# A change to a kernel

A Trainium2 kernel in Tile for eight cores. Each change is traced through the code before it is run; then its result is given, and at the end why.

## The inputs

From the reference program:

~~~python
kernel_name = 'mk_prb_d1_jaxref_r8_ba71ea'
~~~

The reference program's inputs, by name, type and shape, before any split over the cores:

~~~text
L0_attn_x: bfloat16 [4, 512, 256]
L0_attn_pre_norm_w: bfloat16 [256]
L0_attn_w_a: bfloat16 [256, 256]
L0_attn_w_i: bfloat16 [256, 256]
L0_attn_w_v: bfloat16 [256, 256]
L0_attn_out_proj_w: bfloat16 [256, 256]
L0_attn_decay_bias: bfloat16 [256]
L0_attn_ffn_norm_w: bfloat16 [256]
L0_attn_w_gate_up: bfloat16 [256, 2048]
L0_attn_w_down: bfloat16 [1024, 256]
L0_ffn_w_router: bfloat16 [256, 8]
L0_ffn_w_fc: bfloat16 [8, 256, 256]
L0_ffn_w_proj: bfloat16 [8, 256, 256]
~~~

## The kernel

This version passes the check below.

~~~python
import concourse.bass as bass
import concourse.tile as tile
from concourse import mybir
BF = mybir.dt.bfloat16
F32 = mybir.dt.float32
ALU = mybir.AluOpType
ACTF = mybir.ActivationFunctionType
ET = mybir.EngineType
def input_shard_spec():
    return {"L0_attn_x": (("core_a", "core_b"), "hbm", None)}
def kernel(tc, ins, outs):
    nc = tc.nc
    out = outs[0]
    x = ins["L0_attn_x"].rearrange("b (t p) c -> p (b t) c", p=128)
    groups = [list(range(8))]
    V, A, G, T = nc.vector, nc.scalar, nc.gpsimd, nc.tensor
    with (
        tc.sbuf_pool(name="w", bufs=1) as wp,
        tc.sbuf_pool(name="s", bufs=1) as sp,
        tc.sbuf_pool(name="r", bufs=8) as rp,
        tc.psum_pool(name="ps", bufs=6) as pp,
        tc.psum_pool(name="acc", bufs=1) as accp,
        tc.manual_schedule(engines={ET.PE, ET.DVE, ET.Activation}),
    ):
        def ps(dt=F32):
            if dt == F32:
                return pp.tile([128, 2, 256], F32, name="ps")
            return pp.tile([128, 4, 256], BF, name="ps")
        def sb(shape, dt, name):
            return sp.tile(shape, dt, name=name)
        x_sb = sb([128, 2, 256], BF, "x_sb")
        nc.sync.dma_start(x_sb[:], x)
        wr = wp.tile([128, 2, 8], BF, name="wr")
        vecs = sb([128, 3, 2], BF, "vecs")
        with nc.allow_non_contiguous_dma("small vectors"):
            nc.scalar.dma_start(vecs[:, 0, :], ins["L0_attn_pre_norm_w"].rearrange("(k p) -> p k", p=128))
            nc.scalar.dma_start(wr[:], ins["L0_ffn_w_router"].rearrange("(k p) e -> p k e", p=128))
            nc.scalar.dma_start(vecs[:, 1, :], ins["L0_attn_decay_bias"].rearrange("(k p) -> p k", p=128))
            nc.scalar.dma_start(vecs[:, 2, :], ins["L0_attn_ffn_norm_w"].rearrange("(k p) -> p k", p=128))
        w_aiv = wp.tile([128, 3, 2, 256], BF, name="w_aiv")
        for j, n in ((1, "L0_attn_w_i"), (0, "L0_attn_w_a"), (2, "L0_attn_w_v")):
            nc.sync.dma_start(w_aiv[:, j, :, :], ins[n].rearrange("(k p) d -> p k d", p=128))
        wfc = [wp.tile([128, 2, 2, 256], BF, name=f"wfc{q}") for q in range(4)]
        wpj = [wp.tile([128, 2, 2, 256], BF, name=f"wpj{q}") for q in range(4)]
        wo = wp.tile([128, 2, 256], BF, name="wo")
        wgu = [wp.tile([128, 2, 2, 512], BF, name=f"wgu{h}") for h in range(2)]
        wd = wp.tile([128, 8, 256], BF, name="wd")
        def ld_fc(q):
            nc.sync.dma_start(wfc[q][:], ins["L0_ffn_w_fc"][2 * q : 2 * q + 2].rearrange("e (k p) d -> p e k d", p=128))
        def ld_pj(q):
            nc.sync.dma_start(wpj[q][:], ins["L0_ffn_w_proj"][2 * q : 2 * q + 2].rearrange("e (k p) d -> p e k d", p=128))
        ld_fc(0); ld_fc(1); ld_fc(2); ld_pj(0)
        nc.sync.dma_start(wo[:], ins["L0_attn_out_proj_w"].rearrange("(k p) d -> p k d", p=128))
        ld_fc(3); ld_pj(1); ld_pj(2); ld_pj(3)
        gu = ins["L0_attn_w_gate_up"].rearrange("(k p) (g h c) -> p k g h c", p=128, g=2, h=2)
        for h in range(2):
            for k in range(2):
                nc.sync.dma_start(wgu[h][:, k], gu[:, k, :, h, :])
        nc.sync.dma_start(wd[:], ins["L0_attn_w_down"].rearrange("(k p) d -> p k d", p=128))
        pid = V.partition_id()
        dm = sb([128, 512], BF, "dm")
        V.memset(dm[:], 0.0)
        tiny = sb([128, 8], F32, "tiny")
        G.memset(tiny[:], 0.5)
        ones = sb([128, 128], BF, "ones")
        G.memset(ones[:], 1.0)
        ident = sb([128, 128], BF, "ident")
        G.affine_select(out=ident[:], in_=ones[:], compare_op=ALU.is_equal, fill=0.0, base=0, pattern=[[-1, 128]], channel_multiplier=1)
        eps6 = sb([128, 1], F32, "eps6")
        G.memset(eps6[:], 1e-6)
        onef = sb([128, 1], F32, "onef")
        G.memset(onef[:], 1.0)
        d1 = sb([128, 512], F32, "d1")
        G.memset(d1[:], 0.0)
        states = sb([128, 16, 2], F32, "states")
        G.memset(states[:], 0.0)
        qx = sb([128, 2, 4], F32, "qx")
        G.memset(qx[:], 1e-10)
        vf = sb([128, 3, 2], F32, "vf")
        G.tensor_copy(vf[:, 0:2], vecs[:, 0:2])
        A.activation(tiny[:, 0:1], tiny[:, 1:2], ACTF.Sqrt)
        def dummy(n):
            p = ps()
            for _ in range(n):
                T.matmul(p[:].rearrange("p m n -> p (m n)"), dm[:, 0:128], dm[:], start=True, stop=True)
        dummy(3)
        mv = sb([128, 2, 2], F32, "mv")
        sts = [sb([128, 6], F32, f"st{t}") for t in range(2)]
        for t in range(2):
            V.bn_stats(sts[t][:], x_sb[:, t, :])
        for t in range(2):
            V.bn_aggr(mv[:, t, :], sts[t][:])
        sd = sb([128, 2, 2], F32, "sd")
        rg = sb([128, 2, 2], F32, "rg")
        V.tensor_scalar(sd[:, 0, :], mv[:, :, 1], 1e-5, None, ALU.add)
        V.tensor_scalar(sd[:, 1, :], mv[:, :, 1], 1.0 + 1e-6, 1e-11, ALU.mult, ALU.add)
        def transposes(src):
            pt = ps(BF)
            for k in range(2):
                for t in range(2):
                    T.transpose(pt[:, k, t * 128 : t * 128 + 128], src[:, t, k * 128 : k * 128 + 128], ident[:])
            return pt
        ptx = transposes(x_sb)
        xT = sb([128, 2, 256], BF, "xT")
        for k in range(2):
            A.copy(xT[:, k, :], ptx[:, k, :])
        A.activation(sd[:], sd[:], ACTF.Sqrt)
        A.activation(tiny[:, 2:3], tiny[:, 1:2], ACTF.Sigmoid)
        V.reciprocal(rg[:], sd[:])
        hb = sb([128, 2, 256], BF, "hb")
        for t in range(2):
            V.tensor_scalar(hb[:, t, :], x_sb[:, t, :], mv[:, t, 0:1], rg[:, 1, t : t + 1], ALU.subtract, ALU.mult)
        xn = sb([128, 2, 256], F32, "xn")
        xs = sb([128, 2, 256], F32, "xs")
        nmr = sb([128, 2], F32, "nmr")
        pl = ps()
        for t in range(2):
            for k in range(2):
                T.matmul(pl[:, t, 0:8], xT[:, k, t * 128 : t * 128 + 128], wr[:, k, :], start=(k == 0), stop=(k == 1))
        for k in range(2):
            T.matmul(pl[:, 0, 16:24], ones[:], wr[:, k, :], start=(k == 0), stop=(k == 1))
        dummy(2)
        pth = transposes(hb)
        cs = sb([128, 8], F32, "cs")
        V.tensor_copy(cs[:], pl[:, 0, 16:24])
        lg = sb([128, 2, 8], F32, "lg")
        top = sb([128, 2, 8], F32, "top")
        nb = sb([128, 2], F32, "nb")
        r2x = sb([128, 2], F32, "r2x")
        wt = sb([128, 2, 8], BF, "wt")
        sg = sb([128, 2, 8], F32, "sg")
        for t in range(2):
            V.scalar_tensor_tensor(lg[:, t, :], cs[:], mv[:, t, 0:1], pl[:, t, 0:8], ALU.mult, ALU.subtract)
        hT = sb([128, 2, 256], BF, "hT")
        A.activation(hT[:, 1, :], pth[:, 1, :], ACTF.Copy, scale=vf[:, 0, 1:2])
        V.tensor_scalar(hT[:, 0, :], pth[:, 0, :], vf[:, 0, 0:1], None, ALU.mult)
        V.tensor_scalar(lg[:], lg[:], -1.0, None, ALU.mult)
        for t in range(2):
            V.max(top[:, t, :], lg[:, t, :])
        V.tensor_scalar(r2x[:], rg[:, 0, :], 2.0, None, ALU.mult)
        V.tensor_add(nb[:], top[:, :, 0], top[:, :, 1])
        V.scalar_tensor_tensor(nb[:], nb[:], -1.0, rg[:, 0, :], ALU.mult, ALU.mult)
        for t in range(2):
            A.activation(sg[:, t, :], lg[:, t, :], ACTF.Sigmoid, bias=nb[:, t : t + 1], scale=r2x[:, t : t + 1])
        def proj(j):
            p = ps()
            for m in range(2):
                for k in range(2):
                    T.matmul(p[:, m, :], w_aiv[:, j, k, m * 128 : m * 128 + 128], hT[:, k, :], start=(k == 0), stop=(k == 1))
            return p
        xnb = sb([128, 2, 256], BF, "xnb")
        for t in range(2):
            V.tensor_scalar(xnb[:, t, :], x_sb[:, t, :], mv[:, t, 0:1], rg[:, 0, t : t + 1], ALU.subtract, ALU.mult)
        pi = proj(1)
        pa = proj(0)
        pxn = transposes(xnb)
        pv = proj(2)
        ig = sb([128, 512], F32, "ig")
        a = sb([128, 512], F32, "a")
        ac = sb([128, 512], F32, "ac")
        sq = sb([128, 512], F32, "sq")
        A.activation(ig[:], pi[:].rearrange("p m n -> p (m n)"), ACTF.Sigmoid)
        msl = [slice(0, 256), slice(256, 512)]
        for m in range(2):
            A.activation(a[:, msl[m]], pa[:, m, :], ACTF.Sigmoid, bias=vf[:, 1, m : m + 1])
        A.activation(tiny[:, 3:4], tiny[:, 1:2], ACTF.Sqrt)
        for t in range(2):
            V.scalar_tensor_tensor(wt[:, t, :], lg[:, t, :], top[:, t, 1:2], sg[:, t, :], ALU.is_ge, ALU.mult)
        xnT = sb([128, 2, 256], BF, "xnT")
        for k in range(2):
            V.tensor_copy(xnT[:, k, :], pxn[:, k, :])
        d1s = d1[:].rearrange("p (c q) -> p c q", q=64)[:, :, 0]
        acs = ac[:].rearrange("p (c q) -> p c q", q=64)[:, :, 0]
        cp = sb([128, 512], F32, "cp")
        for m in range(2):
            V.tensor_scalar(ac[:, msl[m]], a[:, msl[m]], 1e-10, 1.0, ALU.max, ALU.min)
            G.tensor_mul(sq[:, msl[m]], ac[:, msl[m]], ac[:, msl[m]])
        V.tensor_scalar(d1s, acs, 1e10, None, ALU.mult)
        iv = sb([128, 512], F32, "iv")
        w1 = sb([128, 512], F32, "w1")
        u2 = sb([128, 512], F32, "u2")
        s = sb([128, 512], F32, "s")
        yl = sb([128, 2, 256], BF, "yl")
        mine = sb([128, 2], F32, "mine")
        for m in range(2):
            V.tensor_tensor_scan(cp[:, msl[m]], ac[:, msl[m]], d1[:, msl[m]], 0.0, ALU.mult, ALU.max)
            V.tensor_mul(iv[:, msl[m]], ig[:, msl[m]], pv[:, m, :])
            V.scalar_tensor_tensor(w1[:, msl[m]], cp[:, msl[m]], 1.0, iv[:, msl[m]], ALU.min, ALU.mult)
        for m in range(2):
            A.activation(s[:, msl[m]], sq[:, msl[m]], ACTF.Sqrt, bias=onef[:], scale=-1.0)
            V.scalar_tensor_tensor(u2[:, msl[m]], s[:, msl[m]], 1e-4, w1[:, msl[m]], ALU.max, ALU.mult)
            V.tensor_tensor_scan(yl[:, m, :], ac[:, msl[m]], u2[:, msl[m]], 0.0, ALU.mult, ALU.add)
        V.tensor_copy(mine[:], yl[:, :, 255])
        with tc.collective(replica_groups=groups, shared_outs=[states[:]], sems=1) as cc:
            (recv,) = cc.sems
            inc = cc.remote_dma_broadcast_einops(states[:, 0:8, :], mine[:], remote_sem=recv, repeat="R p f -> S p R f")
            cc.wait_inc(recv, inc, acquire=[states[:]])
        cpe = cp[:].rearrange("p (m j q) -> p m j q", m=2, q=64)
        tot = sb([128, 2, 4], F32, "tot")
        G.tensor_scalar(tot[:], cpe[:, :, :, 63], 1e-10, None, ALU.mult)
        for j in range(1, 4):
            G.tensor_mul(qx[:, :, j], qx[:, :, j - 1], tot[:, :, j - 1])
        P = sb([128, 2, 256], BF, "P")
        for m in range(2):
            G.tensor_mul(P[:, m, :].rearrange("p (j q) -> p j q", q=64), cpe[:, m], qx[:, m, :].unsqueeze(2).to_broadcast([128, 4, 64]))
        r = [None] * 8
        hw = [None] * 8
        wB = [None] * 4
        acc = [accp.tile([128, 256], F32, name=f"acc{t}") for t in range(2)]
        def fc(e):
            q, j = divmod(e, 2)
            ph = ps()
            for m in range(2):
                for k in range(2):
                    T.matmul(ph[:, m, :], wfc[q][:, j, k, m * 128 : m * 128 + 128], xnT[:, k, :], start=(k == 0), stop=(k == 1))
            r[e] = rp.tile([128, 2, 256], BF, name="r")
            A.activation(r[e][:], ph[:], ACTF.Relu)
        def wb(q):
            pw = ps()
            for e in range(2):
                for t in range(2):
                    T.matmul(pw[:, e, t * 128 : t * 128 + 128], wt[:, t, 2 * q + e : 2 * q + e + 1].to_broadcast([128, 128]), ident[:], start=True, stop=True)
            wB[q] = sb([128, 2, 256], BF, f"wB{q}")
            A.copy(wB[q][:], pw[:])
        def hmul(e, eng):
            q, j = divmod(e, 2)
            rw = rp.tile([128, 2, 256], BF, name="rw")
            eng.tensor_mul(rw[:], r[e][:], wB[q][:, j, :].unsqueeze(1).to_broadcast([128, 2, 256]))
            hw[e] = rp.tile([128, 2, 256], BF, name="hw")
            V.tensor_mul(hw[e][:], rw[:], r[e][:])
        def pj(e):
            q, j = divmod(e, 2)
            for t in range(2):
                for k in range(2):
                    T.matmul(acc[t][:], hw[e][:, k, t * 128 : t * 128 + 128], wpj[q][:, j, k, :], start=(e == 0 and k == 0), stop=False, skip_group_check=True)
        fc(0); wb(0); fc(1); fc(2); wb(1); fc(3)
        hmul(0, G); hmul(1, G)
        fc(4); wb(2)
        po = ps()
        for t in range(2):
            for k in range(2):
                T.matmul(po[:, t, :], yl[:, k, t * 128 : t * 128 + 128], wo[:, k, :], start=(t == 0 and k == 0), stop=False, skip_group_check=True)
        hmul(2, V); hmul(3, G)
        pj(0); fc(5); pj(1)
        s_in = sb([128, 2], F32, "s_in")
        idx = nc.s_assert_within(V.snap(pid + 8 - 9 * (pid % 2)), 0, 14)
        V.tensor_copy(s_in[:], states[:, bass.ds(idx, 1), :].rearrange("p a f -> p (a f)"))
        yc = sb([128, 2, 256], BF, "yc")
        for m in range(2):
            V.tensor_scalar(yc[:, m, :], P[:, m, :], s_in[:, m : m + 1], None, ALU.mult)
        for t in range(2):
            for k in range(2):
                T.matmul(po[:, t, :], yc[:, k, t * 128 : t * 128 + 128], wo[:, k, :], start=False, stop=(k == 1), skip_group_check=True)
        for t in range(2):
            G.tensor_scalar(xn[:, t, :], x_sb[:, t, :], mv[:, t, 0:1], None, ALU.subtract)
            G.tensor_scalar(xn[:, t, :], xn[:, t, :], rg[:, 0, t : t + 1], None, ALU.mult)
        x1 = sb([128, 2, 256], F32, "x1")
        h2 = sb([128, 2, 256], BF, "h2")
        xf = sb([128, 2, 256], F32, "xf")
        ssq = sb([128, 2], F32, "ssq")
        junk = sb([128, 2, 256], F32, "junk")
        r2 = sb([128, 2], F32, "r2")
        for t in range(2):
            V.tensor_add(x1[:, t, :], po[:, t, :], xn[:, t, :])
            A.activation(junk[:, t, :], x1[:, t, :], ACTF.Square, accum_out=ssq[:, t : t + 1])
        A.activation(ssq[:], ssq[:], ACTF.Sqrt, bias=eps6[:], scale=1.0 / 256)
        A.activation(tiny[:, 4:5], tiny[:, 1:2], ACTF.Silu)
        V.reciprocal(r2[:], ssq[:])
        for t in range(2):
            V.tensor_scalar(h2[:, t, :], x1[:, t, :], r2[:, t : t + 1], None, ALU.mult)
        G.tensor_copy(vf[:, 2], vecs[:, 2])
        G.tensor_add(xf[:], x1[:], x_sb[:])
        fc(6); wb(3)
        hmul(4, V)
        pj(2); fc(7)
        hmul(5, V)
        pj(3)
        pt2 = transposes(h2)
        h2T = sb([128, 2, 256], BF, "h2T")
        A.activation(h2T[:, 1, :], pt2[:, 1, :], ACTF.Copy, scale=vf[:, 2, 1:2])
        V.tensor_scalar(h2T[:, 0, :], pt2[:, 0, :], vf[:, 2, 0:1], None, ALU.mult)
        hmul(6, V); hmul(7, V)
        for e in range(4, 8):
            pj(e)
        acts = []
        for j in range(4):
            pg, pu = ps(), ps()
            for g, p in ((0, pg), (1, pu)):
                for m in range(2):
                    c0 = ((2 * j + m) % 4) * 128
                    for k in range(2):
                        T.matmul(p[:, m, :], wgu[j // 2][:, k, g, c0 : c0 + 128], h2T[:, k, :], start=(k == 0), stop=(k == 1))
            sl_ = rp.tile([128, 2, 256], BF, name="silu")
            A.activation(sl_[:], pg[:], ACTF.Silu)
            act = sb([128, 2, 256], BF, f"act{j}")
            V.tensor_mul(act[:], sl_[:], pu[:])
            acts.append(act)
        for t in range(2):
            for f in range(8):
                T.matmul(acc[t][:], acts[f // 2][:, f % 2, t * 128 : t * 128 + 128], wd[:, f, :], start=False, stop=(f == 7), skip_group_check=True)
            fin = sb([128, 256], BF, f"fin{t}")
            V.tensor_add(fin[:], acc[t][:], xf[:, t, :])
            every = sb([128, 8, 256], BF, f"every{t}")
            with tc.collective(replica_groups=groups, shared_outs=[every[:]], sems=1, stream=f"g{t}") as cc:
                (recv,) = cc.sems
                inc = cc.remote_dma_broadcast_einops(every[:], fin[:], remote_sem=recv, repeat="R p f -> S p R f")
                cc.wait_inc(recv, inc, acquire=[every[:]])
            nc.sync.dma_start(out.rearrange("b (h t p) c -> p t (b h) c", h=2, t=2)[:, t], every[:])
~~~

## The check

Each version is built for the chip and then run in the instruction-level simulator with its race detector on. The run must end, and the outputs must be finite and agree with the reference within bounds. A version can fail by a data race, a semaphore race, a deadlock, NaN or inf, wrong values, a read of memory that it has not written, or a refusal by the build. The simulator fills memory that was never written with NaN and refuses most reads of bytes that still belong to an earlier tile. Tile gives a tile its slot at its first write; tiles of one tag take their slots in the order in which the code first writes them, while other ready work may be reordered; a deadlock over slots is found when the kernel is built.

## Change 1, to the kernel above

~~~diff
--- before.py
+++ after.py
@@ -20,7 +20,7 @@
         tc.sbuf_pool(name="r", bufs=8) as rp,
         tc.psum_pool(name="ps", bufs=6) as pp,
         tc.psum_pool(name="acc", bufs=1) as accp,
-        tc.manual_schedule(engines={ET.PE, ET.DVE, ET.Activation}),
+        tc.manual_schedule(engines={ET.PE, ET.DVE, ET.Activation, ET.Pool}),
     ):
         def ps(dt=F32):
             if dt == F32:
@@ -33,12 +33,11 @@
         wr = wp.tile([128, 2, 8], BF, name="wr")
         vecs = sb([128, 3, 2], BF, "vecs")
         with nc.allow_non_contiguous_dma("small vectors"):
-            nc.scalar.dma_start(vecs[:, 0, :], ins["L0_attn_pre_norm_w"].rearrange("(k p) -> p k", p=128))
             nc.scalar.dma_start(wr[:], ins["L0_ffn_w_router"].rearrange("(k p) e -> p k e", p=128))
-            nc.scalar.dma_start(vecs[:, 1, :], ins["L0_attn_decay_bias"].rearrange("(k p) -> p k", p=128))
-            nc.scalar.dma_start(vecs[:, 2, :], ins["L0_attn_ffn_norm_w"].rearrange("(k p) -> p k", p=128))
+            for n, name in enumerate(("L0_attn_pre_norm_w", "L0_attn_decay_bias", "L0_attn_ffn_norm_w")):
+                G.dma_start(vecs[:, n, :], ins[name].rearrange("(k p) -> p k", p=128))
         w_aiv = wp.tile([128, 3, 2, 256], BF, name="w_aiv")
-        for j, n in ((1, "L0_attn_w_i"), (0, "L0_attn_w_a"), (2, "L0_attn_w_v")):
+        for j, n in ((0, "L0_attn_w_a"), (1, "L0_attn_w_i"), (2, "L0_attn_w_v")):
             nc.sync.dma_start(w_aiv[:, j, :, :], ins[n].rearrange("(k p) d -> p k d", p=128))
         wfc = [wp.tile([128, 2, 2, 256], BF, name=f"wfc{q}") for q in range(4)]
         wpj = [wp.tile([128, 2, 2, 256], BF, name=f"wpj{q}") for q in range(4)]
@@ -49,15 +48,14 @@
             nc.sync.dma_start(wfc[q][:], ins["L0_ffn_w_fc"][2 * q : 2 * q + 2].rearrange("e (k p) d -> p e k d", p=128))
         def ld_pj(q):
             nc.sync.dma_start(wpj[q][:], ins["L0_ffn_w_proj"][2 * q : 2 * q + 2].rearrange("e (k p) d -> p e k d", p=128))
-        ld_fc(0); ld_fc(1); ld_fc(2); ld_pj(0)
+        ld_fc(0); ld_fc(1); ld_fc(2); ld_pj(0); ld_fc(3)
         nc.sync.dma_start(wo[:], ins["L0_attn_out_proj_w"].rearrange("(k p) d -> p k d", p=128))
-        ld_fc(3); ld_pj(1); ld_pj(2); ld_pj(3)
+        ld_pj(1); ld_pj(2); ld_pj(3)
         gu = ins["L0_attn_w_gate_up"].rearrange("(k p) (g h c) -> p k g h c", p=128, g=2, h=2)
         for h in range(2):
             for k in range(2):
                 nc.sync.dma_start(wgu[h][:, k], gu[:, k, :, h, :])
         nc.sync.dma_start(wd[:], ins["L0_attn_w_down"].rearrange("(k p) d -> p k d", p=128))
-        pid = V.partition_id()
         dm = sb([128, 512], BF, "dm")
         V.memset(dm[:], 0.0)
         tiny = sb([128, 8], F32, "tiny")
@@ -72,18 +70,21 @@
         G.memset(onef[:], 1.0)
         d1 = sb([128, 512], F32, "d1")
         G.memset(d1[:], 0.0)
-        states = sb([128, 16, 2], F32, "states")
-        G.memset(states[:], 0.0)
+        states = sb([128, 8, 2], F32, "states")
         qx = sb([128, 2, 4], F32, "qx")
         G.memset(qx[:], 1e-10)
+        pick = sb([128, 16], F32, "pick")
+        G.memset(pick[:], 0.0)
+        pid = G.partition_id()
+        idx = nc.s_assert_within(G.snap(pid + 8 - 9 * (pid % 2)), 0, 14)
+        G.memset(pick[:, bass.ds(idx, 1)], 1.0)
         vf = sb([128, 3, 2], F32, "vf")
-        G.tensor_copy(vf[:, 0:2], vecs[:, 0:2])
         A.activation(tiny[:, 0:1], tiny[:, 1:2], ACTF.Sqrt)
-        def dummy(n):
+        def dummy(n, cols=512):
             p = ps()
             for _ in range(n):
-                T.matmul(p[:].rearrange("p m n -> p (m n)"), dm[:, 0:128], dm[:], start=True, stop=True)
-        dummy(3)
+                T.matmul(p[:].rearrange("p m n -> p (m n)")[:, 0:cols], dm[:, 0:128], dm[:, 0:cols], start=True, stop=True)
+        dummy(4)
         mv = sb([128, 2, 2], F32, "mv")
         sts = [sb([128, 6], F32, f"st{t}") for t in range(2)]
         for t in range(2):
@@ -92,90 +93,80 @@
             V.bn_aggr(mv[:, t, :], sts[t][:])
         sd = sb([128, 2, 2], F32, "sd")
         rg = sb([128, 2, 2], F32, "rg")
+        V.tensor_scalar(sd[:, 1, :], mv[:, :, 1], 1.0 + 1e-6, 1e-11, ALU.mult, ALU.add)
         V.tensor_scalar(sd[:, 0, :], mv[:, :, 1], 1e-5, None, ALU.add)
-        V.tensor_scalar(sd[:, 1, :], mv[:, :, 1], 1.0 + 1e-6, 1e-11, ALU.mult, ALU.add)
-        def transposes(src):
-            pt = ps(BF)
-            for k in range(2):
-                for t in range(2):
+        def transposes(src, pt=None, ts=range(2)):
+            pt = ps(BF) if pt is None else pt
+            for t in ts:
+                for k in range(2):
                     T.transpose(pt[:, k, t * 128 : t * 128 + 128], src[:, t, k * 128 : k * 128 + 128], ident[:])
             return pt
         ptx = transposes(x_sb)
         xT = sb([128, 2, 256], BF, "xT")
-        for k in range(2):
-            A.copy(xT[:, k, :], ptx[:, k, :])
+        A.copy(xT[:], ptx[:, 0:2, :])
+        dummy(3)
         A.activation(sd[:], sd[:], ACTF.Sqrt)
         A.activation(tiny[:, 2:3], tiny[:, 1:2], ACTF.Sigmoid)
         V.reciprocal(rg[:], sd[:])
         hb = sb([128, 2, 256], BF, "hb")
+        xnb = sb([128, 2, 256], BF, "xnb")
         for t in range(2):
             V.tensor_scalar(hb[:, t, :], x_sb[:, t, :], mv[:, t, 0:1], rg[:, 1, t : t + 1], ALU.subtract, ALU.mult)
-        xn = sb([128, 2, 256], F32, "xn")
-        xs = sb([128, 2, 256], F32, "xs")
-        nmr = sb([128, 2], F32, "nmr")
+        pth = transposes(hb, ts=(0,))
+        transposes(hb, pth, (1,))
+        G.tensor_copy(vf[:, 0:2], vecs[:, 0:2])
         pl = ps()
         for t in range(2):
             for k in range(2):
                 T.matmul(pl[:, t, 0:8], xT[:, k, t * 128 : t * 128 + 128], wr[:, k, :], start=(k == 0), stop=(k == 1))
         for k in range(2):
             T.matmul(pl[:, 0, 16:24], ones[:], wr[:, k, :], start=(k == 0), stop=(k == 1))
-        dummy(2)
-        pth = transposes(hb)
-        cs = sb([128, 8], F32, "cs")
-        V.tensor_copy(cs[:], pl[:, 0, 16:24])
+        hT = sb([128, 2, 256], BF, "hT")
+        for t in range(2):
+            V.tensor_scalar(xnb[:, t, :], x_sb[:, t, :], mv[:, t, 0:1], rg[:, 0, t : t + 1], ALU.subtract, ALU.mult)
+            if t == 0:
+                V.tensor_scalar(hT[:, 0, :], pth[:, 0, :], vf[:, 0, 0:1], None, ALU.mult)
+        A.activation(hT[:, 1, :], pth[:, 1, :], ACTF.Copy, scale=vf[:, 0, 1:2])
+        nmean = sb([128, 2], F32, "nmean")
+        G.tensor_scalar(nmean[:], mv[:, :, 0], -1.0, None, ALU.mult)
+        lr = sb([128, 2, 24], F32, "lr")
+        A.copy(lr[:], pl[:, :, 0:24])
         lg = sb([128, 2, 8], F32, "lg")
+        lg2 = sb([128, 2, 8], F32, "lg2")
         top = sb([128, 2, 8], F32, "top")
-        nb = sb([128, 2], F32, "nb")
-        r2x = sb([128, 2], F32, "r2x")
+        dv = sb([128, 2], F32, "dv")
+        w12 = sb([128, 3, 2], F32, "w12")
         wt = sb([128, 2, 8], BF, "wt")
-        sg = sb([128, 2, 8], F32, "sg")
-        for t in range(2):
-            V.scalar_tensor_tensor(lg[:, t, :], cs[:], mv[:, t, 0:1], pl[:, t, 0:8], ALU.mult, ALU.subtract)
-        hT = sb([128, 2, 256], BF, "hT")
-        A.activation(hT[:, 1, :], pth[:, 1, :], ACTF.Copy, scale=vf[:, 0, 1:2])
-        V.tensor_scalar(hT[:, 0, :], pth[:, 0, :], vf[:, 0, 0:1], None, ALU.mult)
-        V.tensor_scalar(lg[:], lg[:], -1.0, None, ALU.mult)
-        for t in range(2):
-            V.max(top[:, t, :], lg[:, t, :])
-        V.tensor_scalar(r2x[:], rg[:, 0, :], 2.0, None, ALU.mult)
-        V.tensor_add(nb[:], top[:, :, 0], top[:, :, 1])
-        V.scalar_tensor_tensor(nb[:], nb[:], -1.0, rg[:, 0, :], ALU.mult, ALU.mult)
-        for t in range(2):
-            A.activation(sg[:, t, :], lg[:, t, :], ACTF.Sigmoid, bias=nb[:, t : t + 1], scale=r2x[:, t : t + 1])
+        for t in range(2):
+            G.tensor_scalar(lg2[:, t, :], lr[:, 0, 16:24], nmean[:, t : t + 1], None, ALU.mult)
+        G.tensor_add(lg[:], lg2[:], lr[:, :, 0:8])
+        xn = sb([128, 2, 256], F32, "xn")
         def proj(j):
             p = ps()
             for m in range(2):
                 for k in range(2):
                     T.matmul(p[:, m, :], w_aiv[:, j, k, m * 128 : m * 128 + 128], hT[:, k, :], start=(k == 0), stop=(k == 1))
             return p
-        xnb = sb([128, 2, 256], BF, "xnb")
-        for t in range(2):
-            V.tensor_scalar(xnb[:, t, :], x_sb[:, t, :], mv[:, t, 0:1], rg[:, 0, t : t + 1], ALU.subtract, ALU.mult)
+        pxn = transposes(xnb)
+        pa = proj(0)
         pi = proj(1)
-        pa = proj(0)
-        pxn = transposes(xnb)
         pv = proj(2)
+        xnT = sb([128, 2, 256], BF, "xnT")
+        V.tensor_copy(xnT[:], pxn[:, 0:2, :])
+        for t in range(2):
+            V.max(top[:, t, :], lg[:, t, :])
         ig = sb([128, 512], F32, "ig")
         a = sb([128, 512], F32, "a")
         ac = sb([128, 512], F32, "ac")
         sq = sb([128, 512], F32, "sq")
+        msl = [slice(0, 256), slice(256, 512)]
+        for m in range(2):
+            A.activation(a[:, msl[m]], pa[:, m, :], ACTF.Sigmoid, bias=vf[:, 1, m : m + 1])
+        G.tensor_sub(dv[:], top[:, :, 0], top[:, :, 1])
+        G.tensor_mul(dv[:], dv[:], rg[:, 0, :])
+        A.activation(w12[:, 0, :], dv[:], ACTF.Sigmoid)
         A.activation(ig[:], pi[:].rearrange("p m n -> p (m n)"), ACTF.Sigmoid)
-        msl = [slice(0, 256), slice(256, 512)]
-        for m in range(2):
-            A.activation(a[:, msl[m]], pa[:, m, :], ACTF.Sigmoid, bias=vf[:, 1, m : m + 1])
         A.activation(tiny[:, 3:4], tiny[:, 1:2], ACTF.Sqrt)
-        for t in range(2):
-            V.scalar_tensor_tensor(wt[:, t, :], lg[:, t, :], top[:, t, 1:2], sg[:, t, :], ALU.is_ge, ALU.mult)
-        xnT = sb([128, 2, 256], BF, "xnT")
-        for k in range(2):
-            V.tensor_copy(xnT[:, k, :], pxn[:, k, :])
-        d1s = d1[:].rearrange("p (c q) -> p c q", q=64)[:, :, 0]
-        acs = ac[:].rearrange("p (c q) -> p c q", q=64)[:, :, 0]
-        cp = sb([128, 512], F32, "cp")
-        for m in range(2):
-            V.tensor_scalar(ac[:, msl[m]], a[:, msl[m]], 1e-10, 1.0, ALU.max, ALU.min)
-            G.tensor_mul(sq[:, msl[m]], ac[:, msl[m]], ac[:, msl[m]])
-        V.tensor_scalar(d1s, acs, 1e10, None, ALU.mult)
         iv = sb([128, 512], F32, "iv")
         w1 = sb([128, 512], F32, "w1")
         u2 = sb([128, 512], F32, "u2")
@@ -183,27 +174,31 @@
         yl = sb([128, 2, 256], BF, "yl")
         mine = sb([128, 2], F32, "mine")
         for m in range(2):
+            G.tensor_mul(sq[:, msl[m]], a[:, msl[m]], a[:, msl[m]])
+        G.tensor_scalar(w12[:, 1, :], w12[:, 0, :], -1.0, 1.0, ALU.mult, ALU.add)
+        G.tensor_sub(w12[:, 2, :], w12[:, 0, :], w12[:, 1, :])
+        for t in range(2):
+            G.tensor_scalar(lg2[:, t, :], lg[:, t, :], top[:, t, 1:2], w12[:, 1, t : t + 1], ALU.is_ge, ALU.mult)
+            G.tensor_scalar(lg[:, t, :], lg[:, t, :], top[:, t, 0:1], w12[:, 2, t : t + 1], ALU.is_ge, ALU.mult)
+        G.tensor_add(wt[:], lg[:], lg2[:])
+        d1v = d1[:].rearrange("p (c q) -> p c q", q=64)[:, :, 0]
+        acv = ac[:].rearrange("p (c q) -> p c q", q=64)[:, :, 0]
+        cp = sb([128, 512], F32, "cp")
+        for m in range(2):
+            V.tensor_scalar(ac[:, msl[m]], a[:, msl[m]], 1e-10, 1.0, ALU.max, ALU.min)
+            V.tensor_scalar(d1v[:, 4 * m : 4 * m + 4], acv[:, 4 * m : 4 * m + 4], 1e10, None, ALU.mult)
             V.tensor_tensor_scan(cp[:, msl[m]], ac[:, msl[m]], d1[:, msl[m]], 0.0, ALU.mult, ALU.max)
+        for m in range(2):
             V.tensor_mul(iv[:, msl[m]], ig[:, msl[m]], pv[:, m, :])
+        for m in range(2):
             V.scalar_tensor_tensor(w1[:, msl[m]], cp[:, msl[m]], 1.0, iv[:, msl[m]], ALU.min, ALU.mult)
         for m in range(2):
             A.activation(s[:, msl[m]], sq[:, msl[m]], ACTF.Sqrt, bias=onef[:], scale=-1.0)
             V.scalar_tensor_tensor(u2[:, msl[m]], s[:, msl[m]], 1e-4, w1[:, msl[m]], ALU.max, ALU.mult)
             V.tensor_tensor_scan(yl[:, m, :], ac[:, msl[m]], u2[:, msl[m]], 0.0, ALU.mult, ALU.add)
         V.tensor_copy(mine[:], yl[:, :, 255])
-        with tc.collective(replica_groups=groups, shared_outs=[states[:]], sems=1) as cc:
-            (recv,) = cc.sems
-            inc = cc.remote_dma_broadcast_einops(states[:, 0:8, :], mine[:], remote_sem=recv, repeat="R p f -> S p R f")
-            cc.wait_inc(recv, inc, acquire=[states[:]])
-        cpe = cp[:].rearrange("p (m j q) -> p m j q", m=2, q=64)
-        tot = sb([128, 2, 4], F32, "tot")
-        G.tensor_scalar(tot[:], cpe[:, :, :, 63], 1e-10, None, ALU.mult)
-        for j in range(1, 4):
-            G.tensor_mul(qx[:, :, j], qx[:, :, j - 1], tot[:, :, j - 1])
-        P = sb([128, 2, 256], BF, "P")
-        for m in range(2):
-            G.tensor_mul(P[:, m, :].rearrange("p (j q) -> p j q", q=64), cpe[:, m], qx[:, m, :].unsqueeze(2).to_broadcast([128, 4, 64]))
         r = [None] * 8
+        rw = [None] * 8
         hw = [None] * 8
         wB = [None] * 4
         acc = [accp.tile([128, 256], F32, name=f"acc{t}") for t in range(2)]
@@ -222,82 +217,97 @@
                     T.matmul(pw[:, e, t * 128 : t * 128 + 128], wt[:, t, 2 * q + e : 2 * q + e + 1].to_broadcast([128, 128]), ident[:], start=True, stop=True)
             wB[q] = sb([128, 2, 256], BF, f"wB{q}")
             A.copy(wB[q][:], pw[:])
-        def hmul(e, eng):
+        def rmul(e, eng):
             q, j = divmod(e, 2)
-            rw = rp.tile([128, 2, 256], BF, name="rw")
-            eng.tensor_mul(rw[:], r[e][:], wB[q][:, j, :].unsqueeze(1).to_broadcast([128, 2, 256]))
+            rw[e] = rp.tile([128, 2, 256], BF, name="rw")
+            eng.tensor_mul(rw[e][:], r[e][:], wB[q][:, j, :].unsqueeze(1).to_broadcast([128, 2, 256]))
+        def hmul(e):
             hw[e] = rp.tile([128, 2, 256], BF, name="hw")
-            V.tensor_mul(hw[e][:], rw[:], r[e][:])
-        def pj(e):
+            V.tensor_mul(hw[e][:], rw[e][:], r[e][:])
+        def pj(e, ts=range(2)):
             q, j = divmod(e, 2)
+            for t in ts:
+                for k in range(2):
+                    T.matmul(acc[t][:], hw[e][:, k, t * 128 : t * 128 + 128], wpj[q][:, j, k, :], start=(e == 0 and k == 0), stop=False, skip_group_check=True)
+        fc(0); wb(0); fc(1); fc(2); wb(1); fc(3); fc(4); wb(2)
+        for t in range(2):
+            G.tensor_scalar(xn[:, t, :], x_sb[:, t, :], mv[:, t, 0:1], rg[:, 0, t : t + 1], ALU.subtract, ALU.mult)
+        cpe = cp[:].rearrange("p (m j q) -> p m j q", m=2, q=64)
+        tot = sb([128, 2, 4], F32, "tot")
+        with tc.collective(replica_groups=groups, shared_outs=[states[:]], sems=1) as cc:
+            (recv,) = cc.sems
+            inc = cc.remote_dma_broadcast_einops(states[:], mine[:], remote_sem=recv, repeat="R p f -> S p R f")
+            G.tensor_scalar(tot[:], cpe[:, :, :, 63], 1e-10, None, ALU.mult)
+            for j in range(1, 4):
+                G.tensor_mul(qx[:, :, j], qx[:, :, j - 1], tot[:, :, j - 1])
+            P = sb([128, 2, 256], BF, "P")
+            for m in range(2):
+                G.tensor_mul(P[:, m, :].rearrange("p (j q) -> p j q", q=64), cpe[:, m], qx[:, m, :].unsqueeze(2).to_broadcast([128, 4, 64]))
+            po = ps()
             for t in range(2):
                 for k in range(2):
-                    T.matmul(acc[t][:], hw[e][:, k, t * 128 : t * 128 + 128], wpj[q][:, j, k, :], start=(e == 0 and k == 0), stop=False, skip_group_check=True)
-        fc(0); wb(0); fc(1); fc(2); wb(1); fc(3)
-        hmul(0, G); hmul(1, G)
-        fc(4); wb(2)
-        po = ps()
-        for t in range(2):
-            for k in range(2):
-                T.matmul(po[:, t, :], yl[:, k, t * 128 : t * 128 + 128], wo[:, k, :], start=(t == 0 and k == 0), stop=False, skip_group_check=True)
-        hmul(2, V); hmul(3, G)
-        pj(0); fc(5); pj(1)
+                    T.matmul(po[:, t, :], yl[:, k, t * 128 : t * 128 + 128], wo[:, k, :], start=(t == 0 and k == 0), stop=False, skip_group_check=True)
+            rmul(0, V); hmul(0); rmul(1, V); hmul(1); rmul(2, V); hmul(2); rmul(3, V); hmul(3)
+            rmul(4, G)
+            pj(0); fc(5); pj(1); fc(6); wb(3); pj(2); pj(3); fc(7)
+            cc.wait_inc(recv, inc, acquire=[states[:]])
         s_in = sb([128, 2], F32, "s_in")
-        idx = nc.s_assert_within(V.snap(pid + 8 - 9 * (pid % 2)), 0, 14)
-        V.tensor_copy(s_in[:], states[:, bass.ds(idx, 1), :].rearrange("p a f -> p (a f)"))
+        jk = sb([128, 8], F32, "jk")
         yc = sb([128, 2, 256], BF, "yc")
         for m in range(2):
-            V.tensor_scalar(yc[:, m, :], P[:, m, :], s_in[:, m : m + 1], None, ALU.mult)
-        for t in range(2):
-            for k in range(2):
-                T.matmul(po[:, t, :], yc[:, k, t * 128 : t * 128 + 128], wo[:, k, :], start=False, stop=(k == 1), skip_group_check=True)
-        for t in range(2):
-            G.tensor_scalar(xn[:, t, :], x_sb[:, t, :], mv[:, t, 0:1], None, ALU.subtract)
-            G.tensor_scalar(xn[:, t, :], xn[:, t, :], rg[:, 0, t : t + 1], None, ALU.mult)
+            V.scalar_tensor_tensor(jk[:], states[:, :, m], 1.0, pick[:, 0:8], ALU.mult, ALU.mult, accum_out=s_in[:, m : m + 1])
         x1 = sb([128, 2, 256], F32, "x1")
         h2 = sb([128, 2, 256], BF, "h2")
+        h2T = sb([128, 2, 256], BF, "h2T")
         xf = sb([128, 2, 256], F32, "xf")
         ssq = sb([128, 2], F32, "ssq")
-        junk = sb([128, 2, 256], F32, "junk")
+        junk = sb([128, 2, 256], BF, "junk")
         r2 = sb([128, 2], F32, "r2")
+        tk = [slice(0, 128), slice(128, 256)]
+        for t in range(2):
+            for m in range(2):
+                V.tensor_scalar(yc[:, m, tk[t]], P[:, m, tk[t]], s_in[:, m : m + 1], None, ALU.mult)
+        for t in range(2):
+            for k in range(2):
+                T.matmul(po[:, t, :], yc[:, k, tk[t]], wo[:, k, :], start=False, stop=(k == 1), skip_group_check=True)
         for t in range(2):
             V.tensor_add(x1[:, t, :], po[:, t, :], xn[:, t, :])
             A.activation(junk[:, t, :], x1[:, t, :], ACTF.Square, accum_out=ssq[:, t : t + 1])
-        A.activation(ssq[:], ssq[:], ACTF.Sqrt, bias=eps6[:], scale=1.0 / 256)
+            A.activation(ssq[:, t : t + 1], ssq[:, t : t + 1], ACTF.Sqrt, bias=eps6[:], scale=1.0 / 256)
         A.activation(tiny[:, 4:5], tiny[:, 1:2], ACTF.Silu)
-        V.reciprocal(r2[:], ssq[:])
-        for t in range(2):
+        hmul(4)
+        rmul(5, G)
+        G.tensor_copy(vf[:, 2], vecs[:, 2])
+        rmul(6, G)
+        G.tensor_add(xf[:], x1[:], x_sb[:])
+        pj(4)
+        pt2 = ps(BF)
+        for t in range(2):
+            V.reciprocal(r2[:, t : t + 1], ssq[:, t : t + 1])
             V.tensor_scalar(h2[:, t, :], x1[:, t, :], r2[:, t : t + 1], None, ALU.mult)
-        G.tensor_copy(vf[:, 2], vecs[:, 2])
-        G.tensor_add(xf[:], x1[:], x_sb[:])
-        fc(6); wb(3)
-        hmul(4, V)
-        pj(2); fc(7)
-        hmul(5, V)
-        pj(3)
-        pt2 = transposes(h2)
-        h2T = sb([128, 2, 256], BF, "h2T")
-        A.activation(h2T[:, 1, :], pt2[:, 1, :], ACTF.Copy, scale=vf[:, 2, 1:2])
-        V.tensor_scalar(h2T[:, 0, :], pt2[:, 0, :], vf[:, 2, 0:1], None, ALU.mult)
-        hmul(6, V); hmul(7, V)
-        for e in range(4, 8):
-            pj(e)
-        acts = []
-        for j in range(4):
+            transposes(h2, pt2, (t,))
+        for t in range(2):
+            for k in range(2):
+                V.tensor_scalar(h2T[:, k, tk[t]], pt2[:, k, tk[t]], vf[:, 2, k : k + 1], None, ALU.mult)
+        hmul(5)
+        rmul(7, V)
+        hmul(6); hmul(7)
+        acts = [[None] * 2 for _ in range(2)]
+        def gate_up(t, h):
             pg, pu = ps(), ps()
             for g, p in ((0, pg), (1, pu)):
-                for m in range(2):
-                    c0 = ((2 * j + m) % 4) * 128
+                p = p[:].rearrange("p m n -> p (m n)")
+                for f in range(4):
                     for k in range(2):
-                        T.matmul(p[:, m, :], wgu[j // 2][:, k, g, c0 : c0 + 128], h2T[:, k, :], start=(k == 0), stop=(k == 1))
-            sl_ = rp.tile([128, 2, 256], BF, name="silu")
-            A.activation(sl_[:], pg[:], ACTF.Silu)
-            act = sb([128, 2, 256], BF, f"act{j}")
-            V.tensor_mul(act[:], sl_[:], pu[:])
-            acts.append(act)
-        for t in range(2):
-            for f in range(8):
-                T.matmul(acc[t][:], acts[f // 2][:, f % 2, t * 128 : t * 128 + 128], wd[:, f, :], start=False, stop=(f == 7), skip_group_check=True)
+                        T.matmul(p[:, f * 128 : f * 128 + 128], wgu[h][:, k, g, f * 128 : f * 128 + 128], h2T[:, k, tk[t]], start=(k == 0), stop=(k == 1))
+            sl_ = rp.tile([128, 512], BF, name="silu")
+            A.activation(sl_[:], pg[:].rearrange("p m n -> p (m n)"), ACTF.Silu)
+            acts[t][h] = sb([128, 512], BF, f"act{t}{h}")
+            V.tensor_mul(acts[t][h][:], sl_[:], pu[:].rearrange("p m n -> p (m n)"))
+        def down(t, fs=range(8)):
+            for f in fs:
+                T.matmul(acc[t][:], acts[t][f // 4][:, (f % 4) * 128 : (f % 4) * 128 + 128], wd[:, f, :], start=False, stop=(f == 7), skip_group_check=True)
+        def finish(t):
             fin = sb([128, 256], BF, f"fin{t}")
             V.tensor_add(fin[:], acc[t][:], xf[:, t, :])
             every = sb([128, 8, 256], BF, f"every{t}")
@@ -306,3 +316,13 @@
                 inc = cc.remote_dma_broadcast_einops(every[:], fin[:], remote_sem=recv, repeat="R p f -> S p R f")
                 cc.wait_inc(recv, inc, acquire=[every[:]])
             nc.sync.dma_start(out.rearrange("b (h t p) c -> p t (b h) c", h=2, t=2)[:, t], every[:])
+        gate_up(0, 0)
+        pj(5, (0,)); pj(6, (0,)); pj(7, (0,))
+        gate_up(0, 1)
+        gate_up(1, 0)
+        down(0)
+        finish(0)
+        gate_up(1, 1)
+        pj(5, (1,)); pj(6, (1,)); pj(7, (1,))
+        down(1)
+        finish(1)
~~~

### Trace

1. The diff in order.
 - `manual_schedule` gains `ET.Pool`, so the GpSimd stream keeps the written order.
 - `vecs` loads move to `G.dma_start`; the load orders of `w_aiv` and `wfc[3]` change.
 - `states` shrinks to `[128, 8, 2]` and loses its memset; `pick` and a Pool-side `idx` are new.
 - `dummy` gains `cols`; `transposes` gains `pt` and `ts`; the `xT` and `xnT` copies are merged.
 - Router: `lr = pl[:, :, 0:24]`, then arithmetic on GpSimd through `lg2`, `dv`, `w12`.
 - Scan part: `sq` comes from `a`; `d1` is written per half.
 - `hmul` is split into `rmul` and `hmul`; compute moves inside the first collective; `s_in` becomes a masked sum.
 - Tail: per-`t` norm, `gate_up(t, h)`, `down`, `finish`.

2. Vector loads. `enumerate` gives 0 = pre_norm, 1 = decay_bias, 2 = ffn_norm, the same rows as before. The loop stays inside `allow_non_contiguous_dma`. Source and destination shapes are both `[128, 2]`. `vf[:, 0:2]` is copied before `hT` reads it, and `vf[:, 2]` before `h2T` reads it. Closed.

3. `pick`: do even cores select nothing? For pid 0, `idx` = 8; for pid 6, 14; for pid 1, 1+8-9 = 0; for pid 7, 6. `pick` has 16 columns, all zeroed before the one is stored. Only `pick[:, 0:8]` is read, so even cores get zero and odd cores get pid-1. The register is snapped on `G` and used by `G`. `states` is filled by the broadcast, eight ranks for eight columns, before `wait_inc(..., acquire=[states[:]])`, so the missing memset leaves no unwritten column. `accum_out` must sum the products for `s_in` to be right; the Trainium skill does not give the reduce operator of this form, so this stays a small uncertainty.

4. PSUM space and slots. The `ps` pool has six banks and `acc` two, eight in all. First-write order is dummy(4), `ptx`, dummy(3), `pth`, `pl`, `pxn`, `pa`, `pi`, `pv`, then the expert tiles.
 - Before `pxn`, `pth` is last read by the `hT` activation and `pl` by `A.copy(lr[:], ...)`, both earlier in the text.
 - At `pv`, at most `pxn`, `pa`, `pi` and `pv` are live.
 - Across the collective only `po` stays live, while each `fc` or `wb` tile is drained at once by ScalarE.
 - In the tail there are `pt2`, then `pg` and `pu` pairs, each drained in its own call.
 No first write waits for a later reader. Tags `r`, `rw` and `hw` take 8 tiles each in 8 slots, and `silu` takes 4. There is no slot cycle.

5. Merged PSUM reads: is every byte read also written by this tile?
 - `A.copy(xT[:], ptx[:, 0:2, :])`: `transposes` writes k = 0, 1 and columns 0..127 and 128..255, which is all of `0:2`. Closed. The same holds for `pxn[:, 0:2, :]`.
 - `A.copy(lr[:], pl[:, :, 0:24])`: the writers are `pl[:, t, 0:8]` for t = 0, 1 and `pl[:, 0, 16:24]`. No other matmul names `pl`. The read covers 48 columns per partition: t = 0 columns 0..23 and t = 1 columns 0..23. Written are t=0 0..7, t=0 16..23 and t=1 0..7, which is 24 columns. Columns 8..15 of both halves and 16..23 of t = 1 are never written.

6. Can the gap be filled by something else? A `start=True` matmul clears bits, not data, and covers the bank's bits only: the Trainium skill's PSUM page says bytes of the region that the matmul does not write keep their old data. So the gap holds whatever the slot had. If `pl` takes a bank used earlier by `dummy`, whose matmuls write all 512 columns, those bytes belong to an earlier tile and the read is refused. If the bank is fresh, the bytes were never written and hold NaN. Either way it is a read outside what this tile wrote.

7. Does the gap reach a result? `lg2` uses `lr[:, 0, 16:24]` and `lg` uses `lr[:, :, 0:8]`; the unwritten columns of `lr` go nowhere. On a chip the output would be right, so neither wrong values nor a NaN output follows. The fault is in the read itself. The old code read exactly `pl[:, 0, 16:24]` and `pl[:, t, 0:8]`, so it never touched the gap.

8. Router values. `lg` = pl - mean·cs, as before. `w12[:, 0]` = sigmoid of the scaled gap between the top two, `w12[:, 1]` its complement, `w12[:, 2]` the difference. The top entry gets w1 + (w0 - w1) = w0 and the second gets w1. The old sigmoid of 2r·l - r(l1+l2) gives the same two numbers. The `G` operands here are all SBUF, so the PSUM ban for GpSimd is kept.

9. Scan part. `sq` from the unclamped sigmoid `a` differs from the clamped square by at most 1e-20. `d1v[:, 4*m : 4*m+4]` covers chunk starts 0, 64, 128, 192 for m = 0 and 256 to 448 for m = 1, each written before its scan. Closed.

10. Collective body and Pool order. `mine` is written before the block. `rmul(4, G)` needs `r[4]` and `wB[2]`, made before the block by `fc(4); wb(2)`. No instruction inside reads `states`; its first reader follows `wait_inc`. What the builder emits for that wait is not printed, but no written dependency points forward.

11. Accumulation. `po` has `start` only at t = 0, k = 0; t = 1 then finds clear bits and overwrites, and the `yc` matmuls add. `acc[0]` receives experts 0..4, then 5, 6, 7, then `down(0)`; `acc[1]` the same later. Each has its own bank. `gate_up` closes each 128-column group before opening the next in the bank. `acts[t][f // 4]` with `f % 4` matches `wgu[h]` and `wd[:, f, :]`. Closed.

12. Weighing. The one definite fault is `pl[:, :, 0:24]`: half of its columns have no writer in this tile, on every schedule, and it comes early, before the projections. Whether the simulator sees NaN fill or an earlier tile's bytes depends on the slot, but both are the same class. The remaining doubt is a fresh bank whose NaN is copied into unused columns of `lr` without complaint, in which case nothing else found stops the kernel. The forecast is a refused read at the `lr` copy.

Verdict before the run: it reads memory that it has not written, or goes out of bounds (chance of passing: 17 in 100).

### Result

The version read memory that it had not written, or went out of bounds.

~~~text
concourse.bass_interp.WorkerFailure: Worker process crashed during simulation: 1 (exit code 1), 2 (exit code 1), 3 (exit code 1), 4 (exit code 1), 5 (exit code 1), 6 (exit code 1), 7 (exit code 1), 8 (exit code 1)
Worker 1 raised RuntimeError: Attempt to read data for psum tensor ps_236 (id: 5) accessed memory that's partially uninitialized
(The other workers' errors are in this exception's `raised`, and on stderr.)
~~~

## Trying a fix

Step 5 found this fault. The partially uninitialized tensor `ps_236` is most likely its tile `pl`, read by `A.copy(lr[:], pl[:, :, 0:24])`; no other `ps` read has an unwritten gap. The repair must read only the written columns that `lg2` and `lg` use.

~~~diff
--- before.py
+++ after.py
@@ -131,5 +131,6 @@
         G.tensor_scalar(nmean[:], mv[:, :, 0], -1.0, None, ALU.mult)
         lr = sb([128, 2, 24], F32, "lr")
-        A.copy(lr[:], pl[:, :, 0:24])
+        A.copy(lr[:, :, 0:8], pl[:, :, 0:8])
+        A.copy(lr[:, 0, 16:24], pl[:, 0, 16:24])
         lg = sb([128, 2, 8], F32, "lg")
         lg2 = sb([128, 2, 8], F32, "lg2")
~~~

The two copies read 16 and 8 columns, exactly the 24 that the matmuls write, and fill every column of `lr` that GpSimd reads. Both stay at the old place on ScalarE, so slots and their order are unchanged. The first fault may have hidden others: the `accum_out` sum, the dynamic write to `pick`, or the compute inside the collective. No fault was found in those by reading, so a pass is more likely than not. Chance of passing: 77 in 100.

The patched version passed the check.

The run confirms that the over-wide `lr` copy was the fault and that nothing behind it stops the check; the patched version was not run on a chip. The patch cures the fault: the read of unwritten columns is gone. It gives up only the merging of that copy, one ScalarE instruction becoming two; the rest of the change stays. Laying the three results side by side in `pl` would keep one copy.

## Why change 1 failed

The rule is from the message: a PSUM read may not cover memory that the tile's writers left uninitialized, used or not. `start=True` fills nothing there: by the Trainium skill's PSUM page it clears bits, not data, over the bank. The starting kernel escaped because its reads were exact: `pl[:, 0, 16:24]` and `pl[:, t, 0:8]`.

A chip would likely be unharmed: the code uses only `lr[:, 0, 16:24]` and `lr[:, :, 0:8]`, so stale columns reach no output. Not run.

The trace in hindsight. The forecast was right. Step 5 decided it, and its count of 48 read and 24 written holds. Step 4 has one false claim: "at most `pxn`, `pa`, `pi` and `pv` are live". `A.copy(lr[:], ...)` is on ScalarE and the tensor engine does not wait for it before `pv`, so `pl` can still be live: five tiles, not four, within the six banks; its conclusion stands. The result settles the doubt in step 12: the gap is refused, even though the columns are unused. Step 3 left the accumulate operator open; the patched version keeps that line, so its pass shows that it is sound in the simulator. Step 10 left the wait's form open: by default `cc.wait_inc` executes nothing and holds no engine, and this core's later accesses to `states` wait for the count.

To carry over. When several small PSUM reads are merged into one wider copy, list the columns that the matmuls write in that tile and check that the copy's range has no gap, even if the extra columns are never used.
